# A change to a kernel

A Trainium2 kernel in raw Bass. Each change is traced through the code before it is run; then its result is given, and at the end why.

## The inputs

From the reference program:

~~~python
kernel_name = 'mk_gnn_resnorm_d2_gnn_r32_5546b2'
~~~

The reference program's inputs, by name, type and shape:

~~~text
x: float32 [3125, 128]
src: int32 [53125]
dst: int32 [53125]
edge_type_8: int32 [53125]
L0_gnn_W_w: float32 [8, 128, 128]
L0_gnn_W_al: float32 [8, 128, 128]
L0_gnn_W_ar: float32 [8, 128, 128]
L0_gnn_W_res: float32 [128, 128]
L0_gnn_b_res: float32 [128]
L1_gnn_W1: float32 [128, 128]
L1_gnn_b1: float32 [128]
L1_gnn_g1: float32 [128]
L1_gnn_be1: float32 [128]
L1_gnn_W2: float32 [128, 128]
L1_gnn_b2: float32 [128]
L1_gnn_g2: float32 [128]
L1_gnn_be2: float32 [128]
L1_gnn_W3: float32 [128, 128]
L1_gnn_b3: float32 [128]
~~~

## The kernel

This version passes the check below. Parts that the changes do not touch are left out, as marked.

~~~python
import concourse.bass as bass
from concourse import mybir
from contextlib import ExitStack, contextmanager
import numpy as np
F32 = mybir.dt.float32
F16 = mybir.dt.float16
I32 = mybir.dt.int32
ALU = mybir.AluOpType
ACT = mybir.ActivationFunctionType
AX = mybir.AxisListType
P = 128
N = 3125
F = 128
E = 53125
T = 8
EPS = 1e-5
NB = (N + P - 1) // P
LAST = N - (NB - 1) * P
NPAD = NB * P
KT = (E + P - 1) // P
KG = KT + NB + 1
EB = 4
ER = KT // EB
EW = EB * P
ETAIL = E - (ER - 1) * EW
CH = 448
NCH = 7
DW = NCH * CH
NOWHERE = 4095
RING = 4
ROUNDS = (NB - 1) // RING
TB = E // N
MARGIN = 5
GW = 16
GB = P // GW
NG = DW // GW
GH = NG // 2
GR = 32
GROWS = 12
GE = GR * GROWS
GT = GE // P
KW = NB * GW
CROWS = (KT * P + GE) // GR
NTHR = 9
GCODE = 1 << 16
KCODE = 1 << 7
PAD_EDGE = (NOWHERE // GW) * GCODE
TR = 3
TROUNDS = (NB - 1) // TR
BATCH = [(0, 5), (5, 9), (9, 13), (13, 17)]
OHS = 6
AHS = 4
# ... lines 53 to 74 left out
def window_masks():
    gb = (np.arange(ER) * EW * N) // (E * GW) - 3
    g = np.arange(NG + 1)
    m = np.zeros((ER, NTHR + 1, NG + 1), np.float16)
    for k in range(NTHR):
        m[:, k] = g[None] == (gb + k)[:, None]
    m[:, NTHR] = g[None] >= (gb + NTHR)[:, None]
    return m.reshape(ER, -1)
class Chain:
    def __init__(self, eng, sem):
        self.eng, self.sem, self.n, self.at = eng, sem, 0, 0
    def step(self, ins):
        self.n += 1
        ins.then_inc(self.sem, 1)
        self.eng.wait_ge(self.sem, self.at + self.n)
    @contextmanager
    def rounds(self, first, last, per):
        n0 = self.n
        with self.eng.Fori(first, last) as i:
            self.at = (i - first) * per if first else i * per
            yield i
        assert self.n - n0 == per, (self.n - n0, per)
        self.n = n0 + (last - first) * per
        self.at = 0
def build(nc, x, src, dst, etype, W_w, W_res, b_res, W1, b1, g1, be1, W2, b2, g2, be2, W3, b3, const, masks, out):
    ctx = ExitStack()
    with ctx:
        def sb(name, shape, dt):
            return ctx.enter_context(nc.sbuf_tensor(name, shape, dt))
        def sem(name):
            return ctx.enter_context(nc.semaphore(name))
        table = nc.dram_tensor("node_table", (NPAD, T * 2 * F), F16, kind="Internal").ap()
        table_rows = table.rearrange("n (t f) -> (n t) f", f=2 * F)
        res_dram = nc.dram_tensor("residual_rows", (NPAD, F), F32, kind="Internal").ap()
        y_dram = nc.dram_tensor("y_rows", (NPAD, F), F32, kind="Internal").ap()
        dis_dram = nc.dram_tensor("degree_roots", (NB, P), F32, kind="Internal").ap()
        x1_dram = nc.dram_tensor("x1_rows", (NPAD, F), F32, kind="Internal").ap()
        packed = nc.dram_tensor("packed_edges", (CROWS, GR), I32, kind="Internal").ap()
# ... lines 113 to 129 left out
        vall = sb("vall", [P, 8], F32)
        flag = sb("flag", [P, 1], I32)
        valid = sb("valid", [P, 1], F32)
        bst = sb("bst", [P, 8, 6], F32)
# ... lines 134 to 138 left out
        U = sb("U", [P, 8 * F], F32)
        def u(a, n=1):
            return U[:, a * F:(a + n) * F]
        w1t, w2t, w3t, w4t, xs1, hbr, ob1, hb1 = (u(a) for a in range(8))
        R = sb("R", [P, 6400], F32)
        S = R[:, 0:NPAD]
# ... lines 145 to 151 left out
        A = sb("A", [P, NB, DW], F16)
        Aflat = A[:, :, :].rearrange("p s d -> p (s d)")
        taken = [0]
        def early(n, dt=F32, parts=P):
            a = taken[0]
            taken[0] += n
            assert taken[0] * 2 <= NB * DW
            return Aflat[0:parts, 2 * a:2 * (a + n)].bitcast(dt)
# ... lines 160 to 198 left out
        acc = ctx.enter_context(nc.psum_tensor("acc", [P, NCH, 512], F32))
        pst = ctx.enter_context(nc.psum_tensor("pst", [P, 4, P], F32))
# ... lines 201 to 219 left out
        s_vsum = sem("s_vsum")
        s_flag = sem("s_flag")
        s_bnd = sem("s_bnd")
        s_bnp = sem("s_bnp")
# ... lines 224 to 231 left out
        s_vq = sem("s_vq")
        s_pass = sem("s_pass")
        block = ctx.enter_context(nc.Block())
        def blk(c):
            return bass.ds(c * P, P)
        def over_blocks(eng, body):
            with eng.Fori(0, ROUNDS) as i:
                for b in range(RING):
                    body(i * RING + b, i, b)
            body(NB - 1, ROUNDS, 0)
        def rounds_of(b):
            return ROUNDS + (b == 0)
        def table_stored(b):
            return 16 * (TROUNDS + (b == 0)) + 16
        def chunk(c):
            return bass.ds(c * CH, CH)
        def unsorted(eng):
            eng.wait_ge(s_flag, 1)
            return eng.value_load(flag[0:1, 0:1], min_val=0, max_val=1)
        g_et = sem("g_et")
        g_col = sem("g_col")
        g_rl = sem("g_rl")
        g_rt = sem("g_rt")
        g_rh = sem("g_rh")
        g_rm = sem("g_rm")
        g_ro = sem("g_ro")
# ... lines 258 to 267 left out
        g_blk = sem("g_blk")
        g_blk2 = sem("g_blk2")
        g_used = sem("g_used")
        g_res = [sem(f"g_res{b}") for b in range(RING)]
# ... lines 272 to 288 left out
        def agg_pool(pool, q):
            name, k = stages[q]
            rows = table_rows if name == "l0" else y_dram
            with pool.Fori(0, k // 2) as i:
                for b in range(2):
                    pool.wait_ge(g_isl, base_g[q] + i * 2 + b + 1)
                    pool.wait_ge(g_mm, base_mm[q] + i * 2 + b + 1)
                    pool.sem_inc(s_pass, 1)
                    pool.indirect_dma_start(out=(gath16 if name == "l0" else gath)[:, b, :], out_offset=None, in_=rows[:, :],
                                            in_offset=bass.IndirectOffsetOnAxis(ap=islot[:, b:b + 1], axis=0)
                                            ).then_inc(g_ga[b], 16)
        def agg_dve(dve, q):
            name, k = stages[q]
            def tiles(i):
                for b in range(2):
                    if name != "deg":
                        if base_g[q] or not isinstance(i, int):
                            dve.wait_ge(g_ga[b], 16 * (base_g[q] // 2) + i * 16)
                        col = row_col if name == "l0" else src_col
                        nc.vector.tensor_copy(islot[:, b:b + 1], col[:, bass.ds(i * 2 + b, 1)]).then_inc(g_isl, 1)
                    dve.wait_ge(g_mm, base_mm[q] + i * 2 + b + 1)
                    nc.vector.tensor_scalar((onehot16 if name == "l0" else onehot)[:, b, :], iota, dst_col[:, bass.ds(i * 2 + b, 1)], None,
                                            ALU.is_equal).then_inc(g_oh, 1)
# ... lines 312 to 337 left out
        def agg_done(eng, q):
            eng.wait_ge(g_mm, base_mm[q] + 2 + stages[q][1])
# ... lines 340 to 342 left out
            def residual(first, l0):
                def body(c, i, b):
                    sp.wait_ge(g_used, first + c + 1)
                    rows = LAST if isinstance(c, int) else P
                    if l0:
                        sp.dma_start(xs[0:rows, b, :], x[bass.ds(c * P, rows), :]).then_inc(g_res[b], 16)
                        sp.dma_start(rs[:, b, :], res_dram[blk(c), :]).then_inc(g_res[b], 16)
                    else:
                        sp.dma_start(xs[:, b, :], x1_dram[blk(c), :]).then_inc(g_res[b], 16)
                return body
            def result(stage, dram):
                def body(c, i, b):
                    sp.wait_ge(g_blk, NB * stage + c + 1)
                    rows = LAST if dram is out and isinstance(c, int) else P
                    sp.dma_start(dram[bass.ds(c * P, rows), :], ob[0:rows, b, :]).then_inc(g_st[b], 16)
                return body
            sp.sem_inc(g_rs, 16)
            def residual_rows(c):
                rows = LAST if isinstance(c, int) else P
                sp.wait_ge(g_rt, c + 1)
                sp.dma_start(xs[0:rows, 0, :], x[bass.ds(c * P, rows), :]).then_inc(g_rl, 16)
                sp.wait_ge(g_ro, c + 2)
                sp.dma_start(res_dram[blk(c), :], rs[:, 0, :]).then_inc(g_rs, 16)
# ... lines 366 to 378 left out
                def both(c, i, b):
                    load(c, i, b)
                    put(c, i, b)
# ... lines 382 to 409 left out
            def copy_block(stage, func, bias=None, scale=None):
                def body(c, i, b):
                    act.wait_ge(g_tr, NB * stage + c + 1)
                    act.sem_inc(s_pass, 1)
                    kw = {} if bias is None else dict(bias=bias, scale=scale)
                    nc.scalar.activation(hb[:, b, :], gS[:, blk(c)], func, **kw).then_inc(g_hb, 1)
                return body
            def dis_block(c, i, b):
                act.wait_ge(g_tr, c + 1)
                act.sem_inc(s_pass, 1)
                nc.scalar.copy(hb[:, b, :], gB[:, blk(c)]).then_inc(g_hb, 1)
# ... lines 421 to 428 left out
            def l0_block(c, i, b):
                first(c, i, b)
                act.wait_ge(g_exp, c * 2 + 1)
                nc.scalar.activation(w2t, w1t, ACT.Exp).then_inc(g_exp, 1)
                act.wait_ge(g_var, c * 2 + 1)
                nc.scalar.activation(sd[:, 0:1], mv[:, 0, 1:2], ACT.Sqrt, bias=eps[:], scale=1.0).then_inc(g_var, 1)
                act.wait_ge(g_tr2, c + 1)
                act.sem_inc(s_pass, 1)
                nc.scalar.copy(gS[:, blk(c)], pst[:, 2 + b % 2, :]).then_inc(g_back, 1)
# ... lines 438 to 443 left out
                    body = copy_block(2 + j, ACT.Copy)
                elif j < 3:
                    act.wait_ge(g_bn, j)
                    body = copy_block(2 + j, ACT.Relu, gs[:, 1:2], gs[:, 0:1])
                else:
                    body = copy_block(2 + j, ACT.Relu, cols[:, 6:7], 1.0)
                act.wait_ge(g_tr, RING + NB * (2 + j))
                over_blocks(act, body)
                if j < 2:
                    for c in range(NCH):
                        act.wait_ge(g_drain, NCH * (2 + j) + c + 1)
                        nc.scalar.activation(gS[:, chunk(c)], gS[:, chunk(c)], ACT.Identity,
                                             bias=cols[:, 3 * j:3 * j + 1], scale=1.0).then_inc(g_bias, 1)
                    act.wait_ge(g_var, nvar + 1)
                    nc.scalar.activation(sd[:, 0:1], mv[:, 0, 1:2], ACT.Sqrt, bias=eps[:], scale=1.0).then_inc(g_var, 1)
                    nvar += 2
                else:
                    act.wait_ge(g_drain, NCH * (3 + j))
            first = copy_block(6, ACT.Identity, cols[:, 6:7], 1.0)
            def fin_block(c, i, b):
                first(c, i, b)
                act.wait_ge(g_var, nvar + c * 2 + 1)
                nc.scalar.activation(sd[:, 0:1], mv[:, 0, 1:2], ACT.Sqrt, bias=eps[:], scale=1.0).then_inc(g_var, 1)
            act.wait_ge(g_tr, RING + NB * 6)
            over_blocks(act, fin_block)
        def general_dve(dve):
            vq = Chain(dve, g_vq)
            dve.sem_inc(g_used, RING)
            dve.sem_inc(g_blk2, 1)
            dve.wait_ge(g_et, 1)
            for j, col in enumerate((src_col, dst_col)):
                v = nc.vector.tensor_copy(col[:, 0:KT].rearrange("q (p b) -> q b p", b=EB),
                                          acc[:, j, 0:KT].rearrange("q (b p) -> q b p", b=EB))
            v.then_inc(g_col, 1)
            dve.wait_ge(g_const, 1)
            agg_dve(dve, 0)
            dve.wait_ge(g_drain, NCH)
            nc.vector.reciprocal(gB, gB).then_inc(g_dis, 1)
            def dis_block(c, i, b):
                dve.wait_ge(g_tr, RING + c + 1)
                nc.vector.tensor_copy(disC[:, bass.ds(c, 1)], pst[:, b % 2, 0:1]).then_inc(g_blk2, 1)
            over_blocks(dve, dis_block)
            agg_dve(dve, 1)
            def norm(c, nv):
                vq.step(nc.vector.bn_stats(bst[:, 0, :], w3t))
                dve.sem_inc(s_pass, 1)
                nc.vector.bn_aggr(mv[:, 0, :], bst[:, 0, :]).then_inc(g_var, 1)
                dve.wait_ge(g_var, nv + c * 2 + 2)
                vq.step(nc.vector.reciprocal(sd[:, 1:2], sd[:, 0:1]))
            def write_out(c, b, stored, nblk):
                dve.wait_ge(g_st[b], stored)
                nc.vector.tensor_scalar(ob[:, b, :], w3t, mv[:, 0, 0:1], sd[:, 1:2], ALU.subtract,
                                        ALU.mult).then_inc(g_blk, 1)
                dve.wait_ge(g_blk, nblk + c + 1)
            def l0_block(c, i, b):
                dve.wait_ge(g_tr, RING + NB + c + 1)
                dve.wait_ge(g_res[b], 32 * i + 32)
                vq.step(nc.vector.tensor_tensor(w4t, pst[:, b % 2, :], rs[:, b, :], ALU.add))
                nc.vector.tensor_scalar(w1t, w4t, 0.0, None, ALU.min).then_inc(g_exp, 1)
                vq.step(nc.vector.scalar_tensor_tensor(w3t, w4t, 0.0, xs[:, b, :], ALU.max, ALU.add))
                dve.sem_inc(g_used, 1)
                dve.wait_ge(g_exp, c * 2 + 2)
                vq.step(nc.vector.scalar_tensor_tensor(w3t, w2t, -1.0, w3t, ALU.add, ALU.add))
                norm(c, 0)
                write_out(c, b, 16 * i + 16, 0)
            with vq.rounds(0, ROUNDS, RING * 5) as i:
                for b in range(RING):
                    l0_block(i * RING + b, i, b)
            l0_block(NB - 1, ROUNDS, 0)
            nvar = 2 * NB
            for j in range(4):
                def y_block(c, i, b):
                    dve.wait_ge(g_tr, RING + NB * (2 + j) + c + 1)
                    dve.wait_ge(g_st[b], 16 * ((j + 1) * rounds_of(b) + i) + 16)
                    nc.vector.tensor_scalar(ob[:, b, :], pst[:, b % 2, :], disC[:, bass.ds(c, 1)], None,
                                            ALU.mult).then_inc(g_blk, 1)
                over_blocks(dve, y_block)
                agg_dve(dve, 2 + j)
                agg_done(dve, 2 + j)
                for c in range(NCH):
                    nc.vector.tensor_tensor(gS[:, chunk(c)], acc[:, c, 0:CH], gB[:, chunk(c)],
                                            ALU.mult).then_inc(g_drain, 1)
                if j < 2:
                    for c in range(NCH):
                        dve.wait_ge(g_bias, NCH * j + c + 1)
                        w = min(N, (c + 1) * CH) - c * CH
                        v = nc.vector.bn_stats(bst[:, c, :], gS[:, c * CH:c * CH + w])
                    vq.step(v)
                    nc.vector.bn_aggr(mv[:, 0, :], bst[:, 0:NCH, :].rearrange("p c s -> p (c s)")).then_inc(g_var, 1)
                    dve.wait_ge(g_var, nvar + 2)
                    nvar += 2
                    batch_norm(vq, j).then_inc(g_bn, 1)
            def fin_block(c, i, b):
                dve.wait_ge(g_tr, RING + NB * 6 + c + 1)
                dve.wait_ge(g_res[b], 32 * rounds_of(b) + 16 * i + 16)
                vq.step(nc.vector.tensor_tensor(w3t, pst[:, b % 2, :], xs[:, b, :], ALU.add))
                dve.sem_inc(g_used, 1)
                norm(c, nvar)
                write_out(c, b, 16 * (5 * rounds_of(b) + i) + 16, NB * 5)
            with vq.rounds(0, ROUNDS, RING * 3) as i:
                for b in range(RING):
                    fin_block(i * RING + b, i, b)
            fin_block(NB - 1, ROUNDS, 0)
        def general_pe(pe):
            pe.wait_ge(s_w1, 16 * 12)
            pe.sem_inc(g_rt, 1)
            with pe.Fori(0, NB) as c:
                pe.wait_ge(g_rl, 16 * c + 16)
                pe.wait_ge(g_ro, c + 1)
                nc.tensor.transpose(pst[:, 0, :], xs[:, 0, :], ident[:]).then_inc(g_rt, 1)
                pe.wait_ge(g_rh, c + 1)
                nc.tensor.matmul(pst[:, 1, :], hb[:, 0, :], Wres[:], start=True, stop=False)
                nc.tensor.matmul(pst[:, 1, :], ones[0:1, :], bres[:], start=False, stop=True).then_inc(g_rm, 1)
            pe.wait_ge(g_ro, NB + 1)
            for j in range(2):
                for b in range(EB):
                    m = nc.tensor.transpose(acc[:, j, b * ER:(b + 1) * ER], e_f[0:ER, j, b * P:(b + 1) * P],
                                            ident[0:ER, 0:ER])
            m.then_inc(g_et, 1)
            pe.wait_ge(g_col, 1)
            pe.wait_ge(g_const, 1)
            agg_pe(pe, 0)
            pe.sem_inc(g_tr, RING)
            def dis_block(c, i, b):
                pe.wait_ge(g_hb, c + 1)
                pe.wait_ge(g_blk2, c + 1)
                nc.tensor.transpose(pst[:, b % 2, :], hb[:, b, :], ident[:]).then_inc(g_tr, 1)
            over_blocks(pe, dis_block)
            pe.wait_ge(g_blk2, NB + 1)
            agg_pe(pe, 1)
            def l0_block(c, i, b):
                pe.wait_ge(g_hb, NB + c + 1)
                nc.tensor.transpose(pst[:, b % 2, :], hb[:, b, :], ident[:]).then_inc(g_tr, 1)
                pe.wait_ge(g_blk, c + 1)
                nc.tensor.transpose(pst[:, 2 + b % 2, :], ob[:, b, :], ident[:]).then_inc(g_tr2, 1)
            over_blocks(pe, l0_block)
            pe.wait_ge(g_back, NB)
            for j in range(4):
                def y_block(c, i, b):
                    pe.wait_ge(g_hb, NB * (2 + j) + c + 1)
                    pe.wait_ge(g_blk, NB * (j + 1) + c)
                    nc.tensor.matmul(pst[:, b % 2, :], hb[:, b, :], Wc[:, min(j, 2), :], start=True,
                                     stop=True).then_inc(g_tr, 1)
                over_blocks(pe, y_block)
                agg_pe(pe, 2 + j)
            def fin_block(c, i, b):
                pe.wait_ge(g_hb, NB * 6 + c + 1)
                pe.wait_ge(g_blk, NB * 5 + c)
                nc.tensor.transpose(pst[:, b % 2, :], hb[:, b, :], ident[:]).then_inc(g_tr, 1)
            over_blocks(pe, fin_block)
        def batch_norm(vq, j):
            vq.step(nc.vector.reciprocal(sd[:, 1:2], sd[:, 0:1]))
            vq.step(nc.vector.tensor_tensor(gs[:, 0:1], sd[:, 1:2], cols[:, 3 * j + 1:3 * j + 2], ALU.mult))
            vq.step(nc.vector.tensor_tensor(sd[:, 1:2], mv[:, 0, 0:1], gs[:, 0:1], ALU.mult))
            return nc.vector.tensor_tensor(gs[:, 1:2], cols[:, 3 * j + 2:3 * j + 3], sd[:, 1:2], ALU.subtract)
        def power_scale(vq, rows, at, n, times=None):
            b = small[:, 12:12 + n]
            vq.step(nc.vector.reduce_max(b, rows, axis=AX.X))
            if times is not None:
                vq.step(nc.vector.tensor_scalar(b, b, times, None, ALU.mult))
            vq.step(nc.vector.tensor_scalar(b, b, 1e-30, None, ALU.max))
            vq.step(nc.vector.tensor_scalar(b.bitcast(I32), b.bitcast(I32), 0x7F800000, None, ALU.bitwise_and))
            vq.step(nc.vector.tensor_scalar(scl[:, 8 + at:8 + at + n], b, 2.0 ** -14, None, ALU.mult))
            vq.step(nc.vector.reciprocal(scl[:, at:at + n], scl[:, 8 + at:8 + at + n]))
        k_start = sem("k_start")
        k_ix = sem("k_ix")
        k_ld = [sem(f"k_ld{q}") for q in range(4)]
        k_oh = sem("k_oh")
        k_pt = sem("k_pt")
        k_ao = sem("k_ao")
        k_pa = sem("k_pa")
        k_pg = sem("k_pg")
        k_av = sem("k_av")
        k_acc = sem("k_acc")
        k_ldm = sem("k_ldm")
        k_rt = sem("k_rt")
        k_rh = sem("k_rh")
        k_rm = sem("k_rm")
        k_ro = sem("k_ro")
        k_z = sem("k_z")
        k_ex = sem("k_ex")
        k_var = sem("k_var")
        k_sq = sem("k_sq")
        k_ob = sem("k_ob")
        k_x1s = sem("k_x1s")
        k_tx = sem("k_tx")
        k_hbx = sem("k_hbx")
        k_y = sem("k_y")
        k_yh = sem("k_yh")
        k_yl = sem("k_yl")
        k_dt = sem("k_dt")
        k_dr = sem("k_dr")
        k_ds = sem("k_ds")
        k_db = sem("k_db")
        k_js = sem("k_js")
        k_jd = sem("k_jd")
        k_jh = sem("k_jh")
        k_jf = sem("k_jf")
        k_dcc = sem("k_dcc")
        k_ch = sem("k_ch")
        k_se = sem("k_se")
        k_bv = sem("k_bv")
        k_bs = sem("k_bs")
        k_bn = sem("k_bn")
        k_mx = sem("k_mx")
        k_x1l = sem("k_x1l")
        k_fa = sem("k_fa")
        k_ft = sem("k_ft")
        k_fv = sem("k_fv")
        k_fs = sem("k_fs")
        k_fm = sem("k_fm")
# ... lines 655 to 658 left out
        HALF = MARGIN
        L0B = 7 - 1
        NGR = (NB + 3) // 4
        NJ = 1 + (NB - 1) // 4
        first_in = U[:, 512:512 + F]
        def group_in(k):
            return U[:, k * F:(k + 1) * F]
# ... lines 666 to 674 left out
        def batches(last):
            return BATCH[:2] if last else BATCH
        def tiles_of(last, q):
            a, e = batches(last)[q]
            return a, min(e, KT - TB * (NB - 1)) if last else e
        def over_rounds(eng, body):
            body(0, True, False)
            with eng.Fori(1, NB - 1) as j:
                body(j, False, False)
            body(NB - 1, False, True)
        def bank_of(j):
            return j % 2
        def bank(b):
            return b if isinstance(b, int) else bass.ds(b, 1)
        def quick_pool(pool):
            pool.wait_ge(s_idx, 1)
            def gathers(j, first, last):
                for q in range(len(batches(last))):
                    pool.wait_ge(k_ix, 4 * j + q + 1)
                    if not first:
                        pool.wait_ge(k_pt, TB * (j - 1) + BATCH[q][1])
                    pool.sem_inc(s_pass, 1)
                    a, e = tiles_of(last, q)
                    for i in range(a, e):
                        pool.indirect_dma_start(out=ghl[:, i, 0:2 * F], out_offset=None, in_=table_rows[:, :],
                                                in_offset=bass.IndirectOffsetOnAxis(ap=islot_q[:, i:i + 1], axis=0)
                                                ).then_inc(k_ld[q], 16)
# ... lines 702 to 706 left out
            def load(m):
                if not isinstance(m, int) or m:
                    sp.wait_ge(k_z, m)
                rows = LAST if isinstance(m, int) and m == NB - 1 else P
                sp.dma_start(xs1[0:rows], x[bass.ds(m * P, rows), :]).then_inc(k_ldm, 16)
            def store(m):
                sp.wait_ge(k_ob, m + 1)
                sp.dma_start(x1_dram[blk(m), :], ob1).then_inc(k_x1s, 16)
# ... lines 715 to 738 left out
        def quick_act(act):
# ... lines 740 to 745 left out
            def finish_exp(m):
                act.wait_ge(k_z, m + 1)
                nc.scalar.activation(w2t, w1t, ACT.Exp).then_inc(k_ex, 1)
            def finish_roots(m):
                act.wait_ge(k_var, m + 1)
                nc.scalar.activation(sd[:, 0:1], mv[:, 0, 1:2], ACT.Sqrt, bias=eps[:], scale=1.0)
                nc.scalar.activation(sd[:, 1:2], small[:, 20:21], ACT.Sqrt).then_inc(k_sq, 1)
            def finish_turn(m):
                act.wait_ge(k_tx, m + 1)
                nc.scalar.copy(hb1, acc[:, 4, 0:F]).then_inc(k_hbx, 1)
            def residual(m):
                act.wait_ge(k_rt, m + 1)
                nc.scalar.copy(hbr, pst[:, 0, :]).then_inc(k_rh, 1)
            def residual_out(m):
                act.wait_ge(k_rm, m + 1)
                nc.scalar.copy(rs1[:], pst[:, 1, :]).then_inc(k_ro, 1)
            def finish_y(m):
                act.wait_ge(k_y, m + 1)
                act.sem_inc(s_pass, 1)
                nc.scalar.activation(Yhl[:, bass.ds(m, 1), 0:F], acc[:, 5:6, 0:F], ACT.Copy,
                                     scale=dcc[:, bass.ds(m, 1)]).then_inc(k_yh, 1)
            def work(j, first, last):
                n = len(batches(last))
                for q in range(n):
# ... lines 770 to 782 left out
                    if not first and not last and q == 1:
                        finish_exp(j - 1)
                    if not first and q == min(2, n - 1):
                        finish_roots(j - 1)
                    if q == 2:
# ... lines 788 to 806 left out
                def apply(g, cols_in, operand):
                    bias, scale = (gs[:, 1:2], gs[:, 0:1]) if q < 3 else (cols[:, 6:7], 1.0)
                    nc.scalar.activation(operand, S[:, cols_in], ACT.Relu, bias=bias, scale=scale).then_inc(k_js, 1)
                def high(g, blocks):
                    act.wait_ge(k_jd, NJ * (q - 1) + g + 1)
                    act.sem_inc(s_pass, 1)
                    for k, n in enumerate(blocks):
                        v = nc.scalar.activation(Yhl[:, bass.ds(n, 1), 0:F], pst[:, k:k + 1, :], ACT.Copy,
                                                 scale=dcc[:, bass.ds(n, 1)])
                    v.then_inc(k_jh, 1)
                def four(g):
                    return [4 * g - 3 + k for k in range(4)]
# ... lines 819 to 833 left out
            def roots(g):
                w = min(4, NB - 4 * g)
                act.wait_ge(k_fv, g + 1)
                nc.scalar.activation(sdf[:, g % 4, 0:w], mvf[:, g % 4, 0:w, 1], ACT.Sqrt, bias=eps[:],
                                     scale=1.0).then_inc(k_fs, 1)
            def outputs(g):
                w = min(4, NB - 4 * g)
                act.wait_ge(k_fm, g + 1)
                if g >= 2:
                    act.wait_ge(k_out[g % 2], 16 * (g // 2))
                for k in range(w):
                    v = nc.scalar.activation(of[:, g % 2, k * F:(k + 1) * F], wf[:, g % 4, k * F:(k + 1) * F],
                                             ACT.Identity, bias=nshift[:, g % 4, k:k + 1], scale=sdf[:, g % 4, k:k + 1])
                v.then_inc(k_fo, 1)
            def with_bias(g):
                w = min(512, NPAD - 512 * g)
                act.wait_ge(k_se, NCH * 3 + min(NCH, (512 * g + w + CH - 1) // CH))
                if g >= 2:
                    act.wait_ge(k_ft, g - 1)
                nc.scalar.activation(U[:, (g % 2) * 512:(g % 2) * 512 + w], S[:, 512 * g:512 * g + w], ACT.Identity,
                                     bias=cols[:, 6:7], scale=1.0).then_inc(k_fa, 1)
# ... lines 855 to 865 left out
        def quick_dve(dve, vq):
# ... lines 867 to 870 left out
            def finish_z(m, bk):
                dve.wait_ge(k_acc, m + 1)
                dve.wait_ge(k_ro, m + 1)
                stt(w4t, acc[:, bank(bk), 0:F], scl[:, 8:9], rs1[:], ALU.mult, ALU.add)
                vq.step(nc.vector.tensor_scalar(small[:, 20:21], acc[:, bank(bk), F:F + 1], 1.0, None, ALU.add))
                stt(w3t, w4t, 0.0, xs1, ALU.max, ALU.add)
                nc.vector.tensor_scalar(w1t, w4t, 0.0, None, ALU.min).then_inc(k_z, 1)
            def finish_stats(m):
                dve.wait_ge(k_ex, m + 1)
                vq.step(stt(w3t, w2t, -1.0, w3t, ALU.add, ALU.add))
                vq.step(nc.vector.bn_stats(bst[:, 0, :], w3t))
                dve.sem_inc(s_pass, 1)
                nc.vector.bn_aggr(mv[:, 0, :], bst[:, 0, :]).then_inc(k_var, 1)
            def finish_x1(m):
                dve.wait_ge(k_sq, m + 1)
                vq.step(nc.vector.reciprocal(sd[:, 2:4], sd[:, 0:2]))
                if isinstance(m, int) and m == NB - 1:
                    vq.step(nc.vector.tensor_tensor(sd[:, 3:4], sd[:, 3:4], valid[:], ALU.mult))
                nc.vector.tensor_scalar(disC[:, bass.ds(m, 1)], sd[:, 3:4], 1.0, None, ALU.mult)
                nc.vector.tensor_scalar(dcc[:, bass.ds(m, 1)], sd[:, 3:4], scl[:, 1:2], None, ALU.mult)
                dve.wait_ge(k_x1s, 16 * m + 16)
                nc.vector.tensor_scalar(ob1, w3t, mv[:, 0, 0:1], sd[:, 2:3], ALU.subtract, ALU.mult).then_inc(k_ob, 1)
            def finish_low(m):
                dve.wait_ge(k_yh, m + 1)
                stt(Yhl[:, bass.ds(m, 1), F:2 * F].rearrange("p a f -> p (a f)"), acc[:, 5, 0:F],
                    dcc[:, bass.ds(m, 1)], Yhl[:, bass.ds(m, 1), 0:F].rearrange("p a f -> p (a f)"), ALU.mult,
                    ALU.subtract).then_inc(k_yl, 1)
            def work(j, first, last):
                n = len(batches(last))
                for q in range(n):
# ... lines 901 to 920 left out
                    for i in range(a, e):
                        if i >= OHS:
                            dve.wait_ge(k_pt, TB * j + i - OHS + 1)
                        elif not first:
                            before = max(t for t in range(TB) if t % OHS == i)
                            dve.wait_ge(k_pt, TB * (j - 1) + before + 1)
                        w = P if HALF <= i < TB - HALF else 2 * P
# ... lines 928 to 941 left out
            for q in range(4):
                if q:
                    if q == 3:
                        vq.step(nc.vector.reduce_max(small[:, 16:17], mx[:, 0:NCH], axis=AX.X))
                        vq.step(nc.vector.tensor_scalar(small[:, 16:17], small[:, 16:17], cols[:, 6:7], 0.0, ALU.add,
                                                        ALU.max))
                        vq.step(magnitude(wabs[:], Wc[:, 2, :]))
                        nc.vector.tensor_scalar(wabs[:], wabs[:], small[:, 16:17], 1.01, ALU.mult,
# ... lines 950 to 953 left out
                    def low(g, blocks):
                        dve.wait_ge(k_jh, NJ * (q - 1) + g + 1)
                        for k, n in enumerate(blocks):
                            v = stt(Yhl[:, bass.ds(n, 1), F:2 * F].rearrange("p a f -> p (a f)"), pst[:, k, :],
                                    dcc[:, bass.ds(n, 1)], Yhl[:, bass.ds(n, 1), 0:F].rearrange("p a f -> p (a f)"),
                                    ALU.mult, ALU.subtract)
                        v.then_inc(k_jf, 1)
# ... lines 961 to 963 left out
                def stats(c):
                    w = min(N, (c + 1) * CH) - c * CH
                    dve.wait_ge(k_se, NCH * q + c + 1)
                    if q < 2:
                        return nc.vector.bn_stats(bst[:, c, :], S[:, c * CH:c * CH + w])
                    return nc.vector.reduce_max(mx[:, c:c + 1], S[:, c * CH:c * CH + w], axis=AX.X)
                def evacuate(c):
                    dve.wait_ge(k_ch, NCH * q + c + 1)
                    stt(S[:, chunk(c)], acc[:, c, 0:CH], scl[:, 9 + q:10 + q], disB[:, chunk(c)], ALU.mult,
                        ALU.mult).then_inc(k_se, 1)
# ... lines 974 to 991 left out
            def scales(g):
                w = min(4, NB - 4 * g)
                dve.wait_ge(k_fs, g + 1)
                vq.step(nc.vector.reciprocal(sdf[:, g % 4, 0:w], sdf[:, g % 4, 0:w]))
                stt(nshift[:, g % 4, 0:w], mvf[:, g % 4, 0:w, 0], -1.0, sdf[:, g % 4, 0:w], ALU.mult,
                    ALU.mult).then_inc(k_fm, 1)
            def rows(g):
                w = min(4, NB - 4 * g)
                dve.wait_ge(k_ft, g + 1)
                if g >= 4:
                    dve.wait_ge(k_fo, g - 3)
                ps = pst if g % 2 else acc[:, 0, :].rearrange("p (c f) -> p c f", f=F)
                for c0, c1, x1v, off in ((4 * g, min(4 * g + w, S1), x1a, 0), (max(4 * g, S1), 4 * g + w, x1b, S1)):
                    if c0 < c1:
                        lo, hi = c0 - 4 * g, c1 - 4 * g
# ... lines 1007 to 1026 left out
        def quick_pe(pe):
            pe.wait_ge(k_start, 1)
            pe.wait_ge(s_w1, 16 * 12)
            def residual_turn(m):
                pe.wait_ge(k_ldm, 16 * m + 16)
                nc.tensor.transpose(pst[:, 0, :], xs1, ident[:]).then_inc(k_rt, 1)
            def residual_product(m):
                pe.wait_ge(k_rh, m + 1)
                nc.tensor.matmul(pst[:, 1, :], hbr, Wres[:], start=True, stop=False)
                nc.tensor.matmul(pst[:, 1, :], ones[0:1, :], bres[:], start=False, stop=True).then_inc(k_rm, 1)
            def finish_turn(m):
                pe.wait_ge(k_ob, m + 1)
                nc.tensor.transpose(acc[:, 4, 0:F], ob1, ident[:]).then_inc(k_tx, 1)
            def finish_y(m):
                pe.wait_ge(k_hbx, m + 1)
                pe.wait_ge(k_yl, m + 1)
                nc.tensor.matmul(acc[:, 5, 0:F], hb1, Wc[:, 0, :], start=True, stop=True).then_inc(k_y, 1)
# ... lines 1044 to 1092 left out
            def begin_last_chunk(blocks):
                for s in blocks:
                    for half in range(2):
                        nc.tensor.matmul(acc[:, NCH - 1, 0:CH], Yhl[:, s, half * F:(half + 1) * F],
                                         A[:, s, (NCH - 1) * CH:DW], start=(s == 0 and half == 0), stop=False)
# ... lines 1098 to 1105 left out
            for q in range(4):
# ... lines 1107 to 1112 left out
                def job(g, operands):
                    pe.wait_ge(k_js, NJ * (q - 1) + g + 1)
                    for k, operand in enumerate(operands):
                        v = nc.tensor.matmul(pst[:, k, :], operand, Wc[:, min(q, 2), :], start=True, stop=True)
                    v.then_inc(k_jd, 1)
                four = [group_in(k) for k in range(4)]
                def add(s):
                    for half in range(2):
                        for c in range(NCH - (q == 0)):
                            if isinstance(s, int):
                                lhs, rhs = Yhl[:, s, half * F:(half + 1) * F], A[:, s, c * CH:(c + 1) * CH]
                            else:
                                lhs = Yhl[:, bass.ds(s, 1), half * F:(half + 1) * F].rearrange("p a f -> p (a f)")
                                rhs = A[:, bass.ds(s, 1), c * CH:(c + 1) * CH].rearrange("p a f -> p (a f)")
                            nc.tensor.matmul(acc[:, c, 0:CH], lhs, rhs, start=(isinstance(s, int) and half == 0),
                                             stop=False)
# ... lines 1129 to 1139 left out
                def finish_chunk(c, blocks, last=True):
                    out_, cols_ = (acc[:, c:c + 1, 0:CH], slice(c * CH, (c + 1) * CH)) if isinstance(c, int) else \
                        (acc[:, bass.ds(c, 1), 0:CH], bass.ds(c * CH, CH))
                    for s in blocks:
                        for half in range(2):
                            v = nc.tensor.matmul(out_, Yhl[:, s, half * F:(half + 1) * F], A[:, s, cols_],
                                                 start=False, stop=(s == NB - 1 and half == 1))
                    if last:
                        v.then_inc(k_ch, 1)
# ... lines 1149 to 1153 left out
            def turn_rows(g):
                w = min(4, NB - 4 * g)
                pe.wait_ge(k_fa, g + 1)
                if g >= 2:
                    pe.wait_ge(k_fv, g - 1)
                ps = pst if g % 2 else acc[:, 0, :].rearrange("p (c f) -> p c f", f=F)
                for k in range(w):
                    v = nc.tensor.transpose(ps[:, k, :], U[:, (g % 2) * 512 + k * F:(g % 2) * 512 + (k + 1) * F],
                                            ident[:])
                v.then_inc(k_ft, 1)
# ... lines 1164 to 1174 left out
        def load_x(eng, c, b):
            rows = LAST if isinstance(c, int) and c == NB - 1 else P
            eng.dma_start(xs[0:rows, b, :], x[bass.ds(c * P, rows), :]).then_inc(s_xin[b], 16)
# ... lines 1178 to 1194 left out
            def store(c, i, b):
                sp.wait_ge(s_tlo, c + 1)
                sp.dma_start(table[blk(c), :], trow[:, b, :, :].rearrange("p t f -> p (t f)")).then_inc(s_tw[b], 16)
            def stores(first, last):
                with sp.Fori(first, last) as i:
                    for b in range(TR):
                        store(i * TR + b, i, b)
# ... lines 1202 to 1271 left out
            def turned(c, b):
                act.wait_ge(s_xt, c + 1)
                nc.scalar.copy(hb[:, b, :], pst[:, b, :]).then_inc(s_xTs, 1)
            def high(c, i, b):
                act.wait_ge(s_mm1, c + 1)
                act.wait_ge(s_tw[b], 16 * i + 16)
                nc.scalar.activation(trow[:, b, :, 0:F],
                                     acc[:, 2 * b:2 * b + 2, :].rearrange("p a (u f) -> p (a u) f", f=F), ACT.Copy,
                                     scale=scl[:, 0:1]).then_inc(s_thi, 1)
            def turn_and_load(c, b):
                turned(c, b)
                load_x(act, c + TR, b)
# ... lines 1284 to 1315 left out
        def stt(*a, **k):
            return nc.vector.scalar_tensor_tensor(*a, **k)
        def magnitude(o, i):
            return nc.vector.tensor_scalar(o.bitcast(I32), i.bitcast(I32), 0x7FFFFFFF, None, ALU.bitwise_and)
        @block.vector
        def _(dve):
# ... lines 1322 to 1327 left out
            def per_tile(v):
                return v.unsqueeze(2).to_broadcast([ER, EB, P])
            def as_tiles(v):
                return v.rearrange("p (b e) -> p b e", b=EB)
            half = NB // 2
            dve.wait_ge(s_xa[0], 16)
            nc.vector.tensor_reduce(small[:, 3:4], x_all[:, 0:half, :].rearrange("p c f -> p (c f)"), AX.X, ALU.max,
                                    apply_absolute_value=True)
            dve.wait_ge(s_xa[1], 32)
            vq.step(nc.vector.tensor_reduce(small[:, 4:5], x_all[:, half:NB, :].rearrange("p c f -> p (c f)"), AX.X,
                                            ALU.max, apply_absolute_value=True))
            nc.vector.tensor_tensor(bounds[:, 0:1], small[:, 3:4], small[:, 4:5], ALU.max)
            dve.wait_ge(s_w, 16)
            nc.vector.tensor_reduce(bounds[:, 1:1 + F], Ww.rearrange("k (t f) -> k f t", t=T), AX.X, ALU.max,
                                    apply_absolute_value=True).then_inc(s_bnd, 1)
            dve.wait_ge(s_const, 4)
            dve.wait_ge(s_e, 16 * 8)
            nc.vector.tensor_copy(ef[:, 0, :], n)
            vq.step(nc.vector.tensor_copy(ef[:, 1, :], d))
            dve.wait_ge(s_bnp, 1)
            vq.step(nc.vector.tensor_copy(small[:, 5:6], acc[:, 5, 0:1]))
            power_scale(vq, acc[:, 5:6, 1:1 + F], 0, 1, small[:, 5:6])
            dve.sem_inc(s_scl, 1)
            def threshold(m):
                return nc.vector.tensor_scalar(tmp, ef[:, 1, :], cst[0:ER, 8 + m:9 + m], None, ALU.is_lt, ALU.add,
                                               accum_out=cnt[0:ER, m:m + 1])
            def low(c, b):
                dve.wait_ge(s_thi, c + 1)
                stt(trow[:, b, :, F:2 * F], acc[:, 2 * b:2 * b + 2, :].rearrange("p a (u f) -> p (a u) f", f=F),
                    scl[:, 0:1], trow[:, b, :, 0:F], ALU.mult, ALU.subtract).then_inc(s_tlo, 1)
            dve.wait_ge(s_cst, 16 * 2)
            low(0, 0)
            vq.step(threshold(0))
            vq.step(threshold(1))
            vq.step(threshold(2))
            low(1, 1)
            vq.step(threshold(3))
            vq.step(threshold(4))
            low(2, 2)
            vq.step(threshold(5))
            vq.step(threshold(6))
            low(3, 0)
            vq.step(threshold(7))
            vq.step(threshold(8))
            nc.vector.tensor_copy(cnt16[:, 0:NTHR], cnt[0:ER])
            nc.vector.tensor_copy(cnt16[:, NTHR:NTHR + 1], cst[0:ER, 0:1]).then_inc(s_cnt, 1)
            low(4, 1)
            nc.vector.tensor_scalar(t_src[0:ER], n, 7, None, ALU.logical_shift_right)
            vq.step(nc.vector.tensor_scalar(t_dst[0:ER], d, 4, None, ALU.logical_shift_right))
            low(5, 2)
            vq.step(stt(e_pack[0:ER], t_src[0:ER], float(GW * KCODE - P), n, ALU.mult, ALU.add))
            vq.step(stt(e_pack[0:ER], d, float(KCODE), e_pack[0:ER], ALU.mult, ALU.add))
            low(6, 0)
            stt(e_pack[0:ER], t_dst[0:ER], float(GCODE - GW * KCODE), e_pack[0:ER], ALU.mult,
                ALU.add).then_inc(s_pack, 1)
            low(7, 1)
            dve.wait_ge(s_off, 1)
            vq.step(nc.vector.tensor_copy(off_i[0:GH, 0:4], acc[0:GH, 5, 0:4]))
            vq.step(nc.vector.tensor_scalar(off_i[0:GH, 0:2], off_i[0:GH, 0:2], 5, None, ALU.logical_shift_right))
            for h in range(2):
                v = nc.vector.tensor_tensor(g_idx[0:GH, h, :], g_m[0:GH, :],
                                            off_i[0:GH, h:h + 1].to_broadcast([GH, GROWS]), ALU.add)
            v.then_inc(s_gidx, 1)
            low(8, 2)
            nc.vector.tensor_tensor(as_tiles(ef[:, 3, :]), as_tiles(ef[:, 1, :]), per_tile(base), ALU.subtract)
            stt(ef[:, 2, :], n, float(T), e_int[0:ER, 2, :], ALU.mult, ALU.add).then_inc(s_ef, 1)
            stt(small[0:GH, 0:2], off_i[0:GH, 0:2], -float(GR), off_i[0:GH, 2:4], ALU.mult, ALU.add)
            with dve.Fori(3, TROUNDS - 3) as i:
                for b in range(TR):
                    low(i * TR + b, b)
            c = (TROUNDS - 3) * TR
            low(c, 0)
            nc.vector.tensor_copy(valid[:], cst[:, 3:4])
            vq.step(nc.vector.tensor_copy(d_next[0:ER], n_next[0:ER, 0:1]))
            vq.step(nc.vector.tensor_scalar(vall[0:GH, 6:8], small[0:GH, 0:2], float(GE), None, ALU.is_gt))
            vq.step(stt(tmp[:, 0:EW - 1], ef[:, 1, 0:EW - 1], 0.0, ef[:, 1, 1:EW], ALU.add, ALU.is_gt,
                        accum_out=vall[0:ER, 0:1]))
            low(c + 1, 1)
            nc.vector.tensor_tensor(vall[0:ER, 1:2], ef[:, 1, EW - 1:EW], d_next[0:ER], ALU.is_gt)
            nc.vector.tensor_copy(vall[0:ER, 2:3], cnt[0:ER, 0:1])
            nc.vector.tensor_tensor(vall[0:ER, 3:4], cst[0:ER, 0:1], cnt[0:ER, NTHR - 1:NTHR], ALU.subtract)
            vq.step(stt(as_tiles(tmp), as_tiles(ef[:, 1, :]), 0.0, per_tile(base), ALU.add, ALU.is_lt,
                        accum_out=vall[0:ER, 4:5]))
            low(c + 2, 2)
            vq.step(stt(as_tiles(tmp), as_tiles(ef[:, 1, :]), 0.0, per_tile(top), ALU.add, ALU.is_gt,
                        accum_out=vall[0:ER, 5:6]))
            nc.vector.reduce_sum(small[:, 2:3], vall[:], axis=AX.X).then_inc(s_viol, 1)
            c += TR
            low(c, 0)
            dve.wait_ge(s_w1, 16 * 12)
            magnitude(wtmp[:], Wc[:, :, :].rearrange("p j f -> p (j f)"))
            for j in range(2):
                magnitude(small[:, 6 + j:7 + j], cols[:, 3 * j + 1:3 * j + 2])
                v = magnitude(small[:, 8 + j:9 + j], cols[:, 3 * j + 2:3 * j + 3])
            vq.step(v)
            vq.step(stt(small[:, 10:12], small[:, 6:8], 1.01 * N ** 0.5, small[:, 8:10], ALU.mult, ALU.add))
            nc.vector.tensor_scalar(wtmp[:, 0:F], wtmp[:, 0:F], 1.01 * F ** 0.5, None, ALU.mult)
            for j in range(2):
                w = wtmp[:, (1 + j) * F:(2 + j) * F]
                v = nc.vector.tensor_scalar(w, w, small[:, 10 + j:11 + j], None, ALU.mult)
            v.then_inc(s_bnd, 1)
            low(c + 1, 1)
            e, t, w = g_e[0:GH], g_t[0:GH], g_w[0:GH]
            dve.wait_ge(s_gf, 16 * 2 * GROWS)
            nc.vector.tensor_scalar(t, e, P - 1, None, ALU.bitwise_and)
            for h in range(2):
                half_ = slice(h * GE, (h + 1) * GE)
                v = nc.vector.tensor_scalar(w[:, half_], e[:, half_], cst[0:GH, 1 + h:2 + h], None, ALU.subtract)
            vq.step(v)
            low(c + 2, 2)
            vq.step(nc.vector.tensor_scalar(w, w, 7, None, ALU.arith_shift_right))
            nc.vector.tensor_copy(g_a[0:GH], w)
            nc.vector.tensor_copy(g_b[0:GH], t).then_inc(s_gk, 1)
            for c in range(NB - 1 - TR, NB):
                low(c, c % TR)
            dve.wait_ge(s_vsum, 1)
            nc.vector.tensor_scalar(flag[:], acc[:, 6, 4:5], 1.0, None, ALU.min).then_inc(s_flag, 1)
            dve.wait_ge(s_bnp, 2)
            power_scale(vq, pst[:, 0:3, :], 1, 3)
            bad = unsorted(dve)
            with dve.If(bad == 0):
                quick_dve(dve, vq)
            with dve.Else():
                general_dve(dve)
        @block.tensor
        def _(pe):
            pe.wait_ge(s_const, 3)
            def turn(c, count, b):
                pe.wait_ge(s_xin[b], 16 * count + 16)
                if not isinstance(c, int) or c:
                    pe.wait_ge(s_xTs, c)
                nc.tensor.transpose(pst[:, b, :], xs[:, b, :], ident[:]).then_inc(s_xt, 1)
            def products(c, b):
                pe.wait_ge(s_xTs, c + 1)
                if not isinstance(c, int) or c >= 3:
                    pe.wait_ge(s_tlo, c - 2)
                for h in range(2):
                    v = nc.tensor.matmul(acc[:, 2 * b + h, 0:512], hb[:, b, :], Ww[:, h * 512:(h + 1) * 512],
                                         start=True, stop=True)
                v.then_inc(s_mm1, 1)
            def turn_next(i, b):
                turn(i * TR + b + 1, i + (b + 1) // TR, (b + 1) % TR)
            turn(0, 0, 0)
            turn_next(0, 0)
            pe.wait_ge(s_w, 16)
            products(0, 0)
            pe.wait_ge(s_const, 4)
            pe.wait_ge(s_bnd, 1)
            nc.tensor.matmul(acc[:, 5, 0:1 + F], ones[:], bounds[:], start=True, stop=True).then_inc(s_bnp, 1)
            turn_next(0, 1)
            products(1, 1)
            pe.wait_ge(s_scl, 1)
            turn_next(0, 2)
            products(2, 2)
            for b in range(TR):
                turn_next(1, b)
                products(TR + b, b)
            for b in range(2):
                turn_next(2, b)
                products(2 * TR + b, b)
            pe.wait_ge(s_tlo, 2 * TR)
            pe.wait_ge(s_cnt, 1)
            for j in range(4):
                h, nxt = j % 2, j // 2
                for m in range(NTHR + 1):
                    a = m * (NG + 1) + h * GH + nxt
                    v = nc.tensor.matmul(acc[0:GH, 5, j:j + 1], mask16[:, a:a + GH], cnt16[:, m:m + 1], start=(m == 0),
                                         stop=(m == NTHR))
            v.then_inc(s_off, 1)
            turn_next(2, 2)
            pe.wait_ge(s_gidx, 1)
            products(3 * TR - 1, 2)
            with pe.Fori(3, TROUNDS) as i:
                for b in range(TR):
                    turn_next(i, b)
                    products(i * TR + b, b)
            products(NB - 1, 0)
            pe.wait_ge(s_ef, 1)
            pe.wait_ge(s_tlo, NB - 2)
            for j in range(2):
                for b in range(EB):
                    v = nc.tensor.transpose(acc[:, 2 + j, b * ER:(b + 1) * ER], e_f[0:ER, 2 + j, b * P:(b + 1) * P],
                                            ident[0:ER, 0:ER])
            v.then_inc(s_et, 1)
            pe.wait_ge(s_viol, 1)
            nc.tensor.matmul(acc[:, 6, 4:5], ones[:], small[:, 2:3], start=True, stop=True).then_inc(s_vsum, 1)
            pe.wait_ge(s_bnd, 2)
            nc.tensor.matmul(pst[:, 0:3, :].rearrange("p q f -> p (q f)"), ones[:], wtmp[:], start=True,
                             stop=True).then_inc(s_bnp, 1)
            pe.wait_ge(s_gk, 1)
            pe.wait_ge(s_tlo, NB)
            for src_, bank in ((g_a, 4), (g_b, 0)):
                for h in range(2):
                    for e in range(GT):
                        v = nc.tensor.transpose(acc[:, bank + h, e * GH:(e + 1) * GH],
                                                src_[0:GH, h * GE + e * P:h * GE + (e + 1) * P], ident[0:GH, 0:GH])
            v.then_inc(s_gt, 1)
            pe.wait_ge(s_gc, 1)
            bad = unsorted(pe)
            with pe.If(bad == 0):
                quick_pe(pe)
            with pe.Else():
                general_pe(pe)
_INS = ["x", "src", "dst", "edge_type_8", "L0_gnn_W_w", "L0_gnn_W_res", "L0_gnn_b_res",
        "L1_gnn_W1", "L1_gnn_b1", "L1_gnn_g1", "L1_gnn_be1", "L1_gnn_W2", "L1_gnn_b2", "L1_gnn_g2", "L1_gnn_be2",
        "L1_gnn_W3", "L1_gnn_b3"]
def kernel(**inputs):
    import numpy as _np
    import concourse.bacc as _bacc
    from concourse import mybir as _mybir
    from concourse.bass_utils import run_bass_kernel_spmd as _run
    nc = _bacc.Bacc("TRN2", target_bir_lowering=False, num_devices=1)
    arrays, args = {}, []
    for name in _INS:
        a = _np.ascontiguousarray(inputs[name])
        arrays[f"in_{name}_dram"] = a
        args.append(nc.dram_tensor(f"in_{name}_dram", a.shape, _mybir.dt.from_np(a.dtype), kind="ExternalInput").ap())
    c = constants()
    arrays["const_dram"] = c
    args.append(nc.dram_tensor("const_dram", c.shape, _mybir.dt.float32, kind="ExternalInput").ap())
    m = window_masks()
    arrays["masks_dram"] = m
    args.append(nc.dram_tensor("masks_dram", m.shape, _mybir.dt.float16, kind="ExternalInput").ap())
    args.append(nc.dram_tensor("out_0_dram", (N, F), _mybir.dt.float32, kind="ExternalOutput").ap())
# ... lines 1552 to 1555 left out
~~~

## The check

Each version is built for the chip and then run in the instruction-level simulator with its race detector on. The run must end, and the outputs must be finite and agree with the reference within bounds. A version can fail by a data race, a semaphore race, a deadlock, NaN or inf, wrong values, a read of memory that it has not written, or a refusal by the build. The simulator fills memory that was never written with NaN and refuses most reads of bytes that still belong to an earlier tile.

## Change 1, to the kernel above

~~~diff
--- before.py
+++ after.py
@@ -546,6 +546,7 @@
             fin_block(NB - 1, ROUNDS, 0)
         def general_pe(pe):
             pe.wait_ge(s_w1, 16 * 12)
+            pe.wait_ge(g_blk2, 1)
             pe.sem_inc(g_rt, 1)
             with pe.Fori(0, NB) as c:
                 pe.wait_ge(g_rl, 16 * c + 16)
@@ -1441,7 +1442,7 @@
             for c in range(NB - 1 - TR, NB):
                 low(c, c % TR)
             dve.wait_ge(s_vsum, 1)
-            nc.vector.tensor_scalar(flag[:], acc[:, 6, 4:5], 1.0, None, ALU.min).then_inc(s_flag, 1)
+            nc.vector.tensor_scalar(flag[:], acc[:, 6, 4:5], 1.0, None, ALU.max).then_inc(s_flag, 1)
             dve.wait_ge(s_bnp, 2)
             power_scale(vq, pst[:, 0:3, :], 1, 3)
             bad = unsorted(dve)
~~~

### Trace

1. The diff, hunk by hunk.
- Hunk 1: `general_pe` gains `pe.wait_ge(g_blk2, 1)` between `pe.wait_ge(s_w1, 16 * 12)` and `pe.sem_inc(g_rt, 1)`. It touches `g_blk2` and delays the first writes to `pst[:, 0, :]` and `pst[:, 1, :]`.
- Hunk 2: `flag` is computed from `acc[:, 6, 4:5]` with `ALU.max` against 1.0 instead of `ALU.min`. It touches `flag`, `s_flag`, and every `unsorted(eng)` branch.

2. Value of `flag`. `acc[:, 6, 4:5]` is `ones` times `small[:, 2:3]`, the total violation count V. Before, flag = min(V, 1); now flag = max(V, 1), never 0. Every engine that tests `bad == 0` takes the `Else`, the general path. `value_load(..., min_val=0, max_val=1)` holds only if V <= 1. The check on sortedness with a quick path suggests V = 0 for these inputs, giving flag 1, but the generator is left out. If V = 0, the general path never ran in the passing version, so its text needs tracing as new code.

3. The new wait. `general_dve` begins with `dve.sem_inc(g_used, RING)` and `dve.sem_inc(g_blk2, 1)` before any wait, so 1 is reached without help from PE and there is no cycle. Can a different increment meet it? The next increments come from DVE `dis_block` after `g_tr`, which PE raises later. Only the seed can meet it.

4. What does it order? `power_scale(vq, pst[:, 0:3, :], 1, 3)` reads `pst` on DVE after `s_flag` is raised. `pst` is 4 × 128 × 4 = 2048 bytes, one bank. The read is a `vq.step`, which waits for completion before the seed. PE's first transpose into `pst[:, 0, :]` now follows that read, so this hazard is closed.

5. PE residual loop. Trip c waits `g_rl >= 16c+16` and `g_ro >= c+1`, transposes, waits `g_rh >= c+1`, then runs the matmuls into slot 1. SP loads after `g_rt >= c+1` (seed 1 for c = 0, transpose c−1 afterwards) and stores after `g_ro >= c+2`. The final `g_ro >= 26` equals seed plus 25. The ScalarE lines for `g_rh` and `g_ro` are left out, as are `agg_pe`, the rest of `agg_dve` and `general_pool`.

6. `dis_block` and the single bank. PE block c waits `g_blk2 >= c+1`, the seed plus c copies, so the transpose of c follows DVE's copy of c−1. DVE waits `g_tr >= RING + c + 1`. For c = 24: 29 and 25. Serial, no collision.

7. `l0_block` and the same bank. PE transposes into `pst[:, b % 2]`, waits `g_blk >= c+1`, then transposes `ob` into `pst[:, 2 + b % 2]` and increments `g_tr2`. ACT waits `g_tr2 >= c+1` and reads `pst[:, 2 + b % 2]`. PE's next write, block c+1 into `pst[:, (b+1) % 2]`, waits `g_hb >= NB + c + 2`. That increment comes from ACT's `first(c+1)`, queued after the copy of c. The Trainium skill, PSUM page, states the ScalarE queue is strict FIFO and that different columns of one bank collide. FIFO alone does not claim completion of the earlier read; the later activation's completion increment following it is the only ordering here. DVE's read of `pst[:, b % 2]` for c+1 waits `g_tr`, behind the same chain.

8. Reuse on DVE in `l0_block`. `w1t` is written with `g_exp`; ACT waits `c*2+1`, DVE waits `c*2+2` before using `w2t`. The next `w4t` write follows several stepped instructions and the `g_blk` wait in `write_out`. Steps per block: 3 plus 2 in `norm` = 5, matching `RING * 5`; `fin_block` 1 + 2 = 3. `bn_aggr` follows a stepped `bn_stats`. `xs[:, b]` is released by `g_used` after the stepped read.

9. `y_block`, j = 0. PE waits `g_blk >= 25 + c`: for c = 0 all of layer 0, afterwards DVE's read of c−1. DVE waits `g_st[b] >= 16*(rounds_of(b)+i)+16`: b = 0, i = 0 gives 128, seven stores plus a seed; `write_out` uses `16*i+16`, consistent with that seed. `ob[:, b]` was last read on PE by its transpose, closed by DVE's wait on `g_tr`, which PE's later matmul raises. ACT overwrites `hb[:, b]` after `g_tr >= NB*stage + c + 1`, which with seed 4 means block c−4 finished.

10. Drain. `agg_done` precedes the DVE reads of `acc`; ACT bias waits `g_drain >= 7*(2+j)+c+1`, and the next stage waits `g_bn` or `g_drain >= NCH*(3+j)`: j = 2 gives 35 = 14 + 21. For `fin_block`, ACT waited 42 at j = 3... that wait follows the j = 3 blocks and equals 14 + 28, so it is reachable and covers `gS`.

11. Weighing. No printed line gives a certain fault. Risks: V > 1 breaking the load bound, the same-engine ordering in step 7, and unseen general-path lines now running. The riskiest access is PE's first write to `pst` against `power_scale`, closed by `pe.wait_ge(g_blk2, 1)`. The forecast is a pass, with a data race the likeliest alternative.

Verdict before the run: it passes the check (chance of passing: 57 in 100).

### Result

The version passed the check.

## Why change 1 passed

A near version failed with a data race:

~~~text
PsumBankConflict: PSUM bank conflict (core 0): PE WRITE(pst) and the earlier DVE READ(pst) both use PSUM bank 7, partitions 0-31, and nothing orders them: the earlier instruction is DVE instruction #88 and engine PE is only synchronized with DVE instructions through #87.
Prior Instruction I-2663 : DVE TensorReduce wait:S[s_bnp]>=2 out=[dt.float32@small_set+12:[[24, 128], [1, 3]]] in=[dt.float32@pst_set:[[512, 128], [128, 3], [1, 128]]] op=AluOpType.max axis=AxisListType.X  update:S[s_vq]++1
[cut]
~~~

From that version to this one:

~~~diff
--- before.py
+++ after.py
@@ -547,4 +547,5 @@
         def general_pe(pe):
             pe.wait_ge(s_w1, 16 * 12)
+            pe.wait_ge(g_blk2, 1)
             pe.sem_inc(g_rt, 1)
             with pe.Fori(0, NB) as c:
~~~

With `ALU.max` against 1.0, `flag` is never 0, so `bad == 0` fails and the general path runs. The fragile place is its first PSUM write, `nc.tensor.transpose(pst[:, 0, :], xs[:, 0, :], ident[:])`. DVE raises `s_flag` before `power_scale(vq, pst[:, 0:3, :], 1, 3)`, so the flag does not order that read. PE's `pe.wait_ge(s_tlo, NB)` and `pe.wait_ge(s_gk, 1)` also cover only earlier DVE work.

`pst` is 4 × 128 × 4 = 2048 bytes per partition, one bank. The rule comes from the Trainium skill, "PSUM — Partial Sum Buffer": two engines on one bank and quadrant at once collide, and colliding reads return wrong data.

The line that keeps it right is `pe.wait_ge(g_blk2, 1)`. The `reduce_max` is a `vq.step`, so DVE waits for its completion and only later reaches `dve.sem_inc(g_blk2, 1)`. All later increments of `g_blk2` depend on PE's `g_tr`.

The near version lacks only that wait. Its message names PE WRITE(pst) against DVE READ(pst) in bank 7. The prior instruction, I-2663, is a max `TensorReduce` waiting on `s_bnp>=2` and writing `small_set+12`, which is this `reduce_max`. The PE write is likely that transpose. In the original kernel the flag was likely 0, which kept the general path from running. Chip behaviour: not run.

The trace in hindsight. Steps 3 and 4 decided it: the seed of `g_blk2` follows the completed `power_scale` read, the very pair in the near version's message. The counts recount correctly (128, 26, 29, 35, 42). The pass shows that the bound on `value_load` raised no fault, that the unprinted general-path lines run clean, and that the race detector accepts the ScalarE ordering of step 7. It settles nothing about that ordering on the chip. Step 2 guessed V = 0. Steps 5 and 9 rested on left-out lines: the `g_ro` and `g_st` seeds, and the ScalarE increments of `g_rh` and `g_ro`.

To carry over. When a change sends a kernel down a branch it did not take before, list what each engine still does after raising the branch flag. Check that the branch's first write to each PSUM bank waits for the completion of those late reads, and not merely for the flag.
